# A change to a kernel

A Trainium2 kernel in raw Bass. Each change is traced through the code before it is run; then its result is given, and at the end why.

## The inputs

From the reference program:

~~~python
kernel_name = 'mk_conv_preact_d1_conv_nchw256_20b66c'
_drawn_inputs = setup_inputs
def setup_inputs(seed: int = 0):
    np.random.seed(seed)
    _w = jnp.asarray
    def _rec_inputs():
        import jax
        import jax.numpy as jnp
        _gk = jax.random.key(seed)
        x = -2.928e-05 + 0.1 * jax.random.normal(jax.random.fold_in(_gk, 1), (4, 256, 64, 64), jnp.float32)
        return x
    x = _rec_inputs()
    def _L0_conv_setup():
        import jax, jax.numpy as jnp
        import numpy as np
        B, C, H, W = (4, 256, 64, 64)
        CI = C // 2
        EPS = 1e-05
        key = jax.random.key(seed)
        ks = jax.random.split(key, 3)
        return {'x': jax.random.normal(ks[0], (B, C, H, W), dtype=jnp.float32) * 0.1, 'g_w': jax.random.normal(ks[1], (CI, C), dtype=jnp.float32) * 0.05, 'g_b': jnp.zeros((CI,), dtype=jnp.float32), 'W_w': jax.random.normal(ks[2], (C, CI), dtype=jnp.float32) * 0.05, 'W_b': jnp.zeros((C,), dtype=jnp.float32), 'gamma': jnp.ones((C,), dtype=jnp.float32), 'beta': jnp.zeros((C,), dtype=jnp.float32)}
    _L0_conv_all = _L0_conv_setup()
    _L0_conv_in = {k: v for k, v in _L0_conv_all.items() if k in ('g_w', 'g_b', 'W_w', 'W_b', 'gamma', 'beta', )}
    del _L0_conv_all
    return {
        "x": x,
        "L0_conv_g_w": _L0_conv_in["g_w"],
        "L0_conv_g_b": _L0_conv_in["g_b"],
        "L0_conv_W_w": _L0_conv_in["W_w"],
        "L0_conv_W_b": _L0_conv_in["W_b"],
        "L0_conv_gamma": _L0_conv_in["gamma"],
        "L0_conv_beta": _L0_conv_in["beta"],
    }
def setup_inputs(seed=0):
    import zlib
    import numpy as np
    out = dict(_drawn_inputs(seed))
    spreads = {'L0_conv_g_b': (0.0, 0.1),
     'L0_conv_W_b': (0.0, 0.1),
     'L0_conv_gamma': (1.0, 0.2),
     'L0_conv_beta': (0.0, 0.1)}
    factors = {}
    for name, (base, spread) in spreads.items():
        noise = np.random.default_rng([zlib.crc32(name.encode()), seed]).standard_normal(out[name].shape)
        drawn = base * np.exp(spread * noise) if base else spread * noise
        out[name] = jnp.asarray(drawn.astype(out[name].dtype))
    for name, factor in factors.items():
        out[name] = (out[name] * factor).astype(out[name].dtype)
    return out
~~~

## The kernel

This version passes the check below. Parts that the changes do not touch are left out, as marked.

~~~python
from contextlib import ExitStack
import concourse.bass as bass
from concourse import mybir
F32 = mybir.dt.float32
F32R = mybir.dt.float32r
ALU = mybir.AluOpType
ACT = mybir.ActivationFunctionType
AX = mybir.AxisListType
P = 128
B, C, N = 4, 256, 4096
CI = 128
K = C // P
W = 512
NB = N // W
T = W // P
TPB = NB * T
TILES = NB * TPB
# ... lines 18 to 20 left out
SLOTS = 8
LBUFS = 5
HIS, LOS = 3, 2
LAG = 2
# ... lines 25 to 28 left out
CHUNKS = [(j, c) for j in range(NB) for c in range(j, NB)]
CHUNK_NO = {jc: u for u, jc in enumerate(CHUNKS)}
SLOT = [0, 1, 2, 3, 4, 5, 6, 7,
# ... lines 32 to 38 left out
BEFORE = {u: max((v for v in range(u) if SLOT[v] == SLOT[u]), default=None) for u in range(len(CHUNKS))}
# ... lines 40 to 44 left out
def plan_tiles(j):
    first = j + 1 if turned_self(j, j) else j
# ... lines 47 to 54 left out
    left = [(0.06 + 0.84 * (q + 0.5) / nl, q // T, q % T) for q in range(nl)]
    if first > j:
        left += [((0.13 if j == 1 else 0.07) + 0.035 * q, j, q) for q in range(T)]
    return [(c, r) for _, c, r in sorted(right + left)]
ORDER = [plan_tiles(j) for j in range(NB)]
def tile(p):
    j, i = divmod(p, TPB)
    c, r = ORDER[j][i]
    return j, c, r, c < j or turned_self(j, c)
LEFT = [p for p in range(TILES) if tile(p)[3]]
NLEFT = len(LEFT)
RIGHT = [p for p in range(TILES) if not tile(p)[3]]
# ... lines 67 to 79 stand in the diff
    return j * TPB + ORDER[j].index((c, T - 1))
def plan_products():
    at = {}
    for j in range(1, NB):
        n = T * (NB - j)
        steps = range((j - 1) * TPB, (j - 1) * TPB + 25)
        where = [s for s in steps if not tile(s)[3]]
        more = [s for s in steps if tile(s)[3]]
# ... lines 88 to 91 left out
        for q in range(n):
            c, t = j + q // T, q % T
            u = CHUNK_NO[j, c]
            step = where[q * len(where) // n]
            if BEFORE[u] is not None:
                step = max(step, last_use(BEFORE[u]) + 1 + (t // 2 if j == 1 else t))
# ... lines 98 to 108 left out
def plan_exps():
    at = {}
    for j, c in CHUNKS:
# ... lines 112 to 114 left out
        for t in range(T):
            step = j * TPB + ORDER[j].index((c, 0)) - 7 + t
            at[j, c, t] = max(step, min(merged, j * TPB - LAG - 1)) if j else max(step, FIRST_EXP)
    return at
EXP_STEP = plan_exps()
# ... lines 120 to 124 left out
SPILLS = {k: [u for u, (j, c) in enumerate(CHUNKS) if c > j and SLOT[u] == k] for k in range(SLOTS)}
LAST_IN_SLOT = {k: max(u for u in range(len(CHUNKS)) if SLOT[u] == k) for k in range(SLOTS)}
X_AT = (NB - 2) * TPB
STATS_AT = X_AT + 8
GROUP_AT = STATS_AT + NB
XN_AT = GROUP_AT + 4
# ... lines 131 to 140 stand in the diff
            buf.append(None)
# ... lines 142 to 170 stand in the diff
FQ = 4
FW = N // FQ
PIECES = [(b, q) for b in range(B) for q in range(FQ)]
FIN_AT = {X_AT + 2 + 3 * q: (True, 2, q) for q in range(FQ)}
LAST_PRODUCT = max(max(PRODUCT_STEP.values()), SLOT_USE[0], SLOT_USE[1])
FIN_ORDER = [(True, q // FQ, q % FQ) for q in range(2 * FQ)] + [(False, q // FQ, q % FQ) for q in range(2 * FQ)]
FIN_AT |= {LAST_PRODUCT + 2 + 5 * n // 2: piece for n, piece in enumerate(FIN_ORDER)}
assert min(s for s, piece in FIN_AT.items() if piece[:2] == (False, 1)) > max(SLOT_USE[2], SLOT_USE[3]) + 1
# ... lines 179 to 186 left out
        if more and s in NEXT_G_AT:
# ... lines 188 to 199 left out
def nonlocal_block(nc, x, wg, bg, ww, vec, out):
# ... lines 201 to 204 left out
    with ExitStack() as ctx:
        def sb(name, shape, dt=F32):
            return ctx.enter_context(nc.sbuf_tensor(name, shape, dt))
        def psum(name, shape):
            return ctx.enter_context(nc.psum_tensor(name, shape, F32))
        def sem(name):
            return ctx.enter_context(nc.semaphore(name))
        with ExitStack() as scope:
# ... lines 213 to 216 left out
            gh = scoped("gh", [P, NB, T, CI])
            gl = scoped("gl", [P, NB, T, CI])
        fx_a = sb("fx_a", [P, K, N])
        fx_b = sb("fx_b", [P, K, N])
        fy_c = sb("fy_c", [P, N])
        fy_d = sb("fy_d", [P, N])
        ring = sb("ring", [P, SLOTS, T, W])
        xraw = ring[:, SLOTS // 2:, :, :].rearrange("p s t w -> p (s t w)").rearrange("p (k n) -> p k n", k=K)
        fx = [fx_a, fx_b, xraw, fx_a]
        fy = [ring[:, 0:2, :, :].rearrange("p s t w -> p (s t w)"),
              ring[:, 2:4, :, :].rearrange("p s t w -> p (s t w)"),
# ... lines 228 to 233 stand in the diff
        lacc = sb("lacc", [P, W])
        maxrow = sb("maxrow", [P, W])
        yn = sb("yn", [P, W])
# ... lines 237 to 243 stand in the diff
        bgb = sb("bgb", [P, CI])
        vecs = sb("vecs", [P, 3, K])
        bst = sb("bst", [P, K, NB, 6])
        mv = sb("mv", [P, K, 2])
        gst = sb("gst", [P, 4, K])
        neghalf = sb("neghalf", [P, K])
        gnp = sb("gnp", [P, B, 2, K])
        rowm = sb("rowm", [P, T, NB])
# ... lines 252 to 265 left out
        lps = bank[:, 6, :]
        sps = bank[:, 7, :]
# ... lines 268 to 285 left out
        gh_made = sem("gh_made")
        gl_made = sem("gl_made")
# ... lines 288 to 290 left out
        max_own = sem("max_own")
        max_made = sem("max_made")
# ... lines 293 to 299 stand in the diff
        turned = sem("turned")
        hi_made = sem("hi_made")
        lo_made = sem("lo_made")
# ... lines 303 to 309 stand in the diff
        inverse_spread = sem("inverse_spread")
        inverse_taken = sem("inverse_taken")
# ... lines 312 to 319 left out
        fin_x = [sem(f"fin_x{b}") for b in range(B - 1)]
        fin_x_last = [sem(f"fin_x_last{q}") for q in range(FQ)]
        fin_y = [sem(f"fin_y{b}") for b in range(B)]
# ... lines 323 to 328 left out
        def spill_count(n, u):
            mine = SPILLS[SLOT[u]]
            return n * (16 * len(mine)) + 16 * (mine.index(u) + 1)
        def left_at(w):
            j, c, row, _ = tile(LEFT[w])
# ... lines 334 to 340 stand in the diff
        def _(sp):
            def load_x(n, q):
                k, cut = divmod(q, X_CUTS)
                cols = slice(cut * (N // X_CUTS), (cut + 1) * (N // X_CUTS))
                sp.dma_start(xraw[:, k, cols], xd[bass.ds(n, 1), :, k, cols].rearrange("b p n -> p (b n)")
                             ).then_inc(x_in[q], 16)
            def send(n, u):
                sp.wait_ge(f_taken, n * NPROD + PRODUCT_NO[(*CHUNKS[u], T - 1)] + 1)
                sp.dma_start(spill[pair(*CHUNKS[u])], ring[:, SLOT[u], :, :]).then_inc(spilled[SLOT[u]], 16)
# ... lines 350 to 363 stand in the diff
                sp.dma_start(yd[bass.ds(b, 1), :, j * W:(j + 1) * W].rearrange("b p w -> p (b w)"), yn[:, :]
                             ).then_inc(y_stored, 16)
            def load_final(is_x, b, q):
                cols = slice(q * FW, (q + 1) * FW)
                if is_x:
                    sp.dma_start(fx[b][:, :, cols], xd[b, :, :, cols]
                                 ).then_inc(fin_x[b] if b < B - 1 else fin_x_last[q], 16)
                else:
                    sp.dma_start(fy[b][:, cols], yd[b, :, cols]).then_inc(fin_y[b], 16)
# ... lines 373 to 378 stand in the diff
                    if LOAD_STEP[w] == s:
                        load_left(b, w)
                for u in SPILLS_AT.get(s, []):
                    send(b, u)
                if more and s - 1 in NEXT_PRODUCTS:
                    j, c, t = NEXT_PRODUCTS[s - 1]
                    if c > j and t == T - 1:
                        send(b + 1, CHUNK_NO[j, c])
                j, i = divmod(s, TPB)
                if j >= 1 and i == SCALE_AT + LATE[j - 1] + 1:
                    store_y(b, j - 1)
                if tail and s == SCALE_AT + LATE[NB - 1] + 1:
                    store_y(b - 1, NB - 1)
                if not more and s in FIN_AT:
                    is_x, n, q = FIN_AT[s]
                    if q == 0:
# ... lines 395 to 400 stand in the diff
                            sp.wait_ge(y_stored, (B - 1) * (16 * NB))
                    load_final(is_x, n, q)
            for q in range(K * X_CUTS):
                load_x(0, q)
            sp.dma_start(wraw, wg.rearrange("(k p) c -> p k c", p=P)).then_inc(consts_in, 16)
            sp.dma_start(wwt[:, :], ww).then_inc(consts_in, 16)
            sp.dma_start(bgb[:, :], bg.partition_broadcast(P)).then_inc(consts_in, 16)
            sp.dma_start(vecs[:, :, :], vec).then_inc(consts_in, 16)
            for u in SPILLS_AT[-1]:
                send(0, u)
            for s in range(HEAD):
                step(0, s, True)
            with sp.Fori(0, B - 1) as b:
                for s in range(HEAD, TILES):
                    step(b, s, True)
                for s in range(HEAD):
                    step(b + 1, s, True, tail=True)
            for s in range(HEAD, TILES):
# ... lines 419 to 424 stand in the diff
            for q in range(FQ):
                load_final(False, 3, q)
            for f, (b, q) in enumerate(PIECES):
                cols = slice(q * FW, (q + 1) * FW)
                sp.wait_ge(fin_added, f + 1)
                sp.dma_start(outd[b, :, :, cols], fx[b][:, :, cols]
                             ).then_inc(fin_out if b > 0 else fin_out_first[q], 16)
                if b == 1:
                    sp.wait_ge(fin_out_first[q], 16)
                    load_final(True, B - 1, q)
            sp.wait_ge(fin_out, 16 * (B - 1) * FQ)
        @block.gpsimd
        def _(pool):
# ... lines 438 to 440 left out
            def make_xl(n, c):
                cols = slice(c * W, (c + 1) * W)
                pool.wait_ge(xh_made, n * NB + c + 1)
                nc.gpsimd.tensor_tensor(xl[:, :, cols], xraw[:, :, cols], xh[:, :, cols].bitcast(F32),
# ... lines 445 to 452 stand in the diff
                for w in range(NLEFT):
                    if more and w == AHEAD[GROUP_AT + 2]:
                        rstd(b + 1)
                    for c in range(NB):
                        if more and w == AHEAD[XN_AT + c]:
                            make_xl(b + 1, c)
                    for s, c in NEXT_G_AT.items():
                        if more and w == AHEAD[s]:
                            make_gl(b + 1, c)
                    j = tile(LEFT[w])[0]
                    if w == LEFT_OF[j][0]:
                        pool.wait_ge(maxrow_made, b * (NB - 1) + j)
                    if LEFT_BUF[w] is not None:
                        mine = LOADS[LEFT_BUF[w]]
                        pool.wait_ge(loaded[LEFT_BUF[w]], b * (16 * len(mine)) + 16 * (mine.index(w) + 1))
                    nc.gpsimd.tensor_tensor(left_at(w), left_at(w), maxrow[:, :],
# ... lines 469 to 475 stand in the diff
            nc.gpsimd.affine_select(out=ident[:, :], in_=ident[:, :], compare_op=ALU.not_equal, fill=1.0, base=0,
                                    pattern=[[-1, P]], channel_multiplier=1)
# ... lines 478 to 489 left out
            with pool.Fori(0, B - 1) as b:
                image(b, True)
            image(B - 1, False)
# ... lines 493 to 495 left out
        def _(act):
            def make_xh(n, c):
# ... lines 498 to 507 stand in the diff
                    act.wait_ge(max_made, b * NB + j + 1)
                    if c > j:
                        act.wait_ge(spilled[SLOT[u]], spill_count(b, u))
                nc.scalar.activation(ring[:, SLOT[u], t, :], ring[:, SLOT[u], t, :], ACT.Exp,
                                     bias=nmax[:, j % 2, t:t + 1], accum_out=rsum[:, j % 2, t, c:c + 1]
                                     ).then_inc(right_exp, 1)
            def take_maxrow(b, j):
                act.wait_ge(rows_made, b * (NB - 1) + j)
                if j > 1:
                    act.wait_ge(left_sub, b * NLEFT + LEFT_OF[j][0])
                nc.scalar.copy(maxrow[:, :], sps).then_inc(maxrow_made, 1)
# ... lines 519 to 538 stand in the diff
                    act.wait_ge(wy_made, b * (K * NB) + K * j)
                    act.wait_ge(y_stored, b * (16 * NB) + 16 * j)
# ... lines 541 to 548 stand in the diff
                    act.wait_ge(wy_made, b * (K * NB))
# ... lines 550 to 562 stand in the diff
                if more and s - TILES in EXPS_AT:
# ... lines 564 to 574 stand in the diff
                    make_xh(b + 1, s - XN_AT)
            act.wait_ge(consts_in, 16 * 4)
            nc.scalar.copy(wgh[:, :, :], wraw).then_inc(wg_hi, 1)
            for c in range(NB):
                make_xh(0, c)
            for c in NEXT_G_AT.values():
                make_gh(0, c, first=True)
            for s in range(FIRST_EXP, 0):
                for x3 in EXPS_AT[s]:
                    exp_right(0, *x3)
                if s + LAG >= 0:
                    split_hi(0, s + LAG, first=True)
            for s in range(HEAD):
                step(0, s, True, first=True)
            with act.Fori(0, B - 1) as b:
                for s in range(HEAD, TILES):
                    step(b, s, True)
                for s in range(HEAD):
# ... lines 593 to 599 stand in the diff
                if b == B - 1:
                    act.wait_ge(fin_x_last[q], 16)
                elif q == 0:
                    act.wait_ge(fin_x[b], 16 * FQ)
                for k in range(K):
                    px = fx[b][:, k, q * FW:(q + 1) * FW]
                    last = nc.scalar.activation(px, px, ACT.Identity,
                                                scale=gnp[:, b, 1, k:k + 1], bias=shift[:, b, k:k + 1])
                last.then_inc(fin_scaled, 1)
        @block.vector
        def _(dve):
            def count_x(n, i):
# ... lines 612 to 614 left out
                for cc in (c, c + 1):
                    last = nc.vector.bn_stats(bst[:, k, cc, :], xraw[:, k, cc * W:(cc + 1) * W])
                last.then_inc(counted, 1)
            def group(n, stage):
                if stage == 0:
                    dve.wait_ge(counted, n * NB + NB)
                    nc.vector.memset(gst[:, 3, :], 0.0)
                    for k in range(K):
                        last = nc.vector.bn_aggr(mv[:, k, :], bst[:, k, :, :])
                    last.then_inc(gn_in, 1)
                elif stage == 1:
                    dve.wait_ge(gn_avg, n * 2 + 1)
                    nc.vector.tensor_copy(gst[:, 0, :], sps[:, 0:K]).then_inc(gn_own, 1)
                    dve.wait_ge(gn_own, n * 3 + 1)
                    nc.vector.tensor_tensor(gst[:, 1, :], mv[:, :, 0], gst[:, 0, :], ALU.subtract).then_inc(gn_own, 1)
# ... lines 630 to 633 left out
                elif stage == 2:
                    dve.wait_ge(gn_avg, n * 2 + 2)
                    nc.vector.tensor_scalar(gst[:, 2, :], sps[:, K:2 * K], GN_EPS, None, ALU.add).then_inc(gn_var, 1)
# ... lines 637 to 642 left out
            def make_xn(n, c):
                cols = slice(c * W, (c + 1) * W)
                for k in range(K):
                    last = nc.vector.tensor_scalar(xraw[:, k, cols], xraw[:, k, cols], gst[:, 0, k:k + 1],
                                                   gst[:, 3, k:k + 1], ALU.subtract, ALU.mult)
# ... lines 648 to 661 stand in the diff
                u = CHUNK_NO[j, c]
                if t == 0:
                    if BEFORE[u] is not None:
                        dve.wait_ge(tile_used, n * TILES + last_use(BEFORE[u]) + 1)
                    else:
                        if before:
                            dve.wait_ge(tile_used, n * TILES + SLOT_USE[u] + 1 - TILES)
                        if u >= SLOTS // 2:
                            dve.wait_ge(xl_made, n * NB + NB)
                dve.wait_ge(f_made, n * NPROD + s + 1)
                src = fps[:, s % 2, :]
                last = nc.vector.tensor_scalar(ring[:, SLOT[u], t, :], src, 1.0, None, ALU.mult, ALU.max,
                                               accum_out=rowm[:, t, c:c + 1])
                if c > j:
                    cm = colmax[:, c - 1, :]
                    if j == 0 and t == 0:
                        last = nc.vector.tensor_copy(cm, src)
                    else:
                        if t > 0:
                            dve.wait_ge(f_taken, n * NPROD + s)
                        last = nc.vector.tensor_tensor(cm, src, cm, ALU.max)
                last.then_inc(f_taken, 1)
            def merge_max(n, j):
# ... lines 685 to 690 left out
                else:
                    nc.vector.tensor_reduce(mx[:, 0, :], rowm[:, :, j:], AX.X, ALU.max)
                    dve.wait_ge(cols_made, n * (NB - 1) + j)
                    nc.vector.tensor_reduce(mx[:, 1, :], sps.rearrange("p (t c) -> p t c", t=T),
                                            AX.X, ALU.max).then_inc(max_own, 1)
                    dve.wait_ge(max_own, steps + 2 * j)
                    nc.vector.tensor_tensor(own_max, mx[:, 0, :], mx[:, 1, :], ALU.max).then_inc(max_own, 1)
# ... lines 698 to 717 stand in the diff
                first = j + 1 if turned_self(j, j) else j
                nc.vector.tensor_reduce(lsum[:, :], rsum[:, j % 2, :, first:], AX.X, ALU.add).then_inc(right_summed, 1)
            def invert(b, j):
                dve.wait_ge(right_summed, b * NB + j + 1)
                if j > 0:
                    dve.wait_ge(left_summed, b * (NB - 1) + j)
                    nc.vector.tensor_tensor(lsum[:, :], lps[:, 0:2 * T].rearrange("p (t o) -> p t o", o=2)[:, :, 0],
# ... lines 725 to 727 left out
            def scale(b, j):
                dve.wait_ge(inverse_taken, b * NB + j + 1)
                nc.vector.tensor_tensor(yn[:, :], yps[:, j % 2, :], yn[:, :], ALU.mult).then_inc(y_made, 1)
            def count_wy(b, j, h):
                dve.wait_ge(wy_made, b * (K * NB) + K * j + h + 1)
                nc.vector.bn_stats(bns[:, h, bass.ds(b * NB + j, 1), :].rearrange("p n s -> p (n s)"), sps
# ... lines 734 to 740 stand in the diff
                    add_bias(b, G_AT[p - 1], first)
                if more and p - 1 in NEXT_G_AT:
                    add_bias(b + 1, NEXT_G_AT[p - 1])
                if j >= 1 and i == INVERT_AT + LATE[j - 1]:
                    invert(b, j - 1)
                if more and 0 <= p - GROUP_AT < 4:
# ... lines 747 to 776 left out
            nc.vector.tensor_tensor(wgl[:, :, :], wraw, wgh[:, :, :].bitcast(F32), ALU.subtract).then_inc(wg_lo, 1)
# ... lines 778 to 797 left out
            dve.wait_ge(wy_counted, B * K * NB)
            for k in range(K):
                last = nc.vector.bn_aggr(bnmv[:, k, :], bns[:, k, :, :])
            last.then_inc(bn_own, 1)
# ... lines 802 to 810 left out
            nc.vector.tensor_tensor(bnp[:, 2, :], vecs[:, 2, :], bnp[:, 2, :], ALU.subtract).then_inc(bn_own, 1)
# ... lines 812 to 814 left out
            for b in range(B):
                last = nc.vector.tensor_tensor(shift[:, b, :], bnp[:, 3, :], gnp[:, b, 0, :], ALU.subtract)
            last.then_inc(bn_ready, 1)
            for f, (b, q) in enumerate(PIECES):
                dve.wait_ge(fin_scaled, f + 1)
                dve.wait_ge(fin_wy, f + 1)
                for k in range(K):
                    px = fx[b][:, k, q * FW:(q + 1) * FW]
                    wy = bank[:, 4 * (f % 2) + 2 * k:4 * (f % 2) + 2 * k + 2, :].rearrange("p a w -> p (a w)")
                    last = nc.vector.scalar_tensor_tensor(out=px, in0=wy, scalar=bnp[:, 1, k:k + 1], in1=px,
                                                          op0=ALU.mult, op1=ALU.add)
                last.then_inc(fin_added, 1)
        @block.tensor
        def _(pe):
# ... lines 829 to 835 left out
            def multiply(n, j, c, t, first=False):
# ... lines 837 to 844 left out
                for k in range(K):
                    nc.tensor.matmul(dst, xh[:, k, rows], xh[:, k, cols], start=(k == 0), stop=False)
                    nc.tensor.matmul(dst, xh[:, k, rows], xl[:, k, cols], start=False, stop=False)
                    last = nc.tensor.matmul(dst, xl[:, k, rows], xh[:, k, cols], start=False, stop=(k == K - 1))
                last.then_inc(f_made, 1)
            def make_g(b, c, first=False):
# ... lines 851 to 854 left out
                for r in range(T):
                    rows = slice(c * W + r * P, c * W + (r + 1) * P)
                    dst = sps[:, r * CI:(r + 1) * CI]
                    for k in range(K):
                        nc.tensor.matmul(dst, xh[:, k, rows], wgh[:, k, :], start=(k == 0), stop=False)
                        nc.tensor.matmul(dst, xh[:, k, rows], wgl[:, k, :], start=False, stop=False)
                        last = nc.tensor.matmul(dst, xl[:, k, rows], wgh[:, k, :], start=False, stop=(k == K - 1))
                last.then_inc(g_made, 1)
            def turn(b, p, first=False):
                j, c, r, left = tile(p)
                if left:
                    return
# ... lines 867 to 875 stand in the diff
                                               ring[:, k, t, r * P:(r + 1) * P], ident[:, :])
                last.then_inc(turned, 1)
            def attend(b, p, first=False):
                j, c, r, left = tile(p)
                i = p % TPB
# ... lines 881 to 901 stand in the diff
                image = n - order[at][0]
                ahead, kind, j, h = order[at - 1] if at else (0, "g", 0, LAST_HEAD_G)
# ... lines 904 to 906 left out
                elif kind == "cols":
                    pe.wait_ge(max_made, n * NB + j + 1)
                elif kind == "rows":
# ... lines 910 to 916 left out
            def turn_cols(b, j):
                shared_free(b, "cols", j)
                pe.wait_ge(f_taken, b * NPROD + PRODUCT_NO[j - 1, j, T - 1] + 1)
                for t in range(T):
                    last = nc.tensor.transpose(sps[:, t * P:(t + 1) * P], colmax[:, j - 1, t * P:(t + 1) * P],
                                               ident[:, :])
                last.then_inc(cols_made, 1)
            def spread_rows(b, j):
                shared_free(b, "rows", j)
                for t in range(T):
                    last = nc.tensor.matmul(sps[:, t * P:(t + 1) * P], rmax[:, j % 2, t:t + 1].broadcast_to([P, P]),
# ... lines 928 to 942 stand in the diff
                pe.wait_ge(inverted, b * NB + j + 1)
                for t in range(T):
                    last = nc.tensor.matmul(lps[:, t * P:(t + 1) * P], linv[:, t:t + 1].broadcast_to([P, P]),
                                            ident[:, :], start=True, stop=True)
                last.then_inc(inverse_spread, 1)
# ... lines 948 to 952 left out
            def step(b, p, more, tail=False, first=False):
# ... lines 954 to 1008 left out
            for f, (b, q) in enumerate(PIECES):
                if f == 0:
                    pe.wait_ge(wy_counted, B * K * NB)
# ... lines 1012 to 1015 left out
                for k in range(K):
                    for h in range(FW // W):
                        last = nc.tensor.matmul(bank[:, 4 * (f % 2) + 2 * k + h, :], wwt[:, k * P:(k + 1) * P],
                                                fy[b][:, q * FW + h * W:q * FW + (h + 1) * W], start=True, stop=True)
                last.then_inc(fin_wy, 1)
_INS = ("x", "wg", "bg", "ww", "vec")
def kernel(x, L0_conv_g_w, L0_conv_g_b, L0_conv_W_w, L0_conv_W_b, L0_conv_gamma, L0_conv_beta):
# ... lines 1023 to 1029 stand in the diff
        wg=np.ascontiguousarray(np.transpose(L0_conv_g_w)),
        bg=np.ascontiguousarray(L0_conv_g_b),
        ww=np.ascontiguousarray(np.transpose(L0_conv_W_w)),
# ... lines 1033 to 1036 left out
    out = nc.dram_tensor("out_dram", (B, C, N), F32, kind="ExternalOutput").ap()
# ... lines 1038 to 1040 left out
~~~

## The check

Each version is built for the chip and then run in the instruction-level simulator with its race detector on. The run must end, and the outputs must be finite and agree with the reference within bounds. A version can fail by a data race, a semaphore race, a deadlock, NaN or inf, wrong values, a read of memory that it has not written, or a refusal by the build. The simulator fills memory that was never written with NaN and refuses most reads of bytes that still belong to an earlier tile.

## Change 1, to the kernel above

~~~diff
--- before.py
+++ after.py
@@ -67,13 +67,17 @@
 LEFT_NO = {p: w for w, p in enumerate(LEFT)}
 RIGHT_NO = {p: n for n, p in enumerate(RIGHT)}
 LEFT_OF = {j: [w for w, p in enumerate(LEFT) if p // TPB == j] for j in range(1, NB)}
-PE_SUMS = (NB - 2, NB - 1)
-ADDED = [w for w, p in enumerate(LEFT) if p // TPB not in PE_SUMS]
-NADD = len(ADDED)
-HI_BUF = [p % HIS for p in range(TILES - 1)] + [1]
-HI_BEFORE = [max(q for q in range(p - 2 * HIS, p) if HI_BUF[q % TILES] == HI_BUF[p]) for p in range(TILES)]
-ADDS_AT = [[w for w in ADDED if min(LEFT[w] + 1, (LEFT[w] // TPB + 1) * TPB - 1) == p] for p in range(TILES)]
-IN_PSUM = [p for p in range(TILES) if not tile(p)[3] or p // TPB in PE_SUMS]
+FULL = range(3, NB)
+SPLIT = [p for p in range(TILES) if not (tile(p)[3] and p // TPB in FULL)]
+SPLIT_NO = {p: n for n, p in enumerate(SPLIT)}
+NSPLIT = len(SPLIT)
+assert NSPLIT % LOS == 0
+HI_BUF = [n % HIS for n in range(NSPLIT)]
+HI_BEFORE = [max(q for q in range(n - 2 * HIS, n) if HI_BUF[q % NSPLIT] == HI_BUF[n]) for n in range(NSPLIT)]
+def split_tile(n):
+    return SPLIT[n % NSPLIT] + n // NSPLIT * TILES
+ADDS_AT = [[w for w in range(NLEFT) if min(LEFT[w] + 1, (LEFT[w] // TPB + 1) * TPB - 1) == p] for p in range(TILES)]
+IN_PSUM = [p for p in range(TILES) if not tile(p)[3]]
 PSUM_NO = {p: n for n, p in enumerate(IN_PSUM)}
 def last_use(u):
     j, c = CHUNKS[u]
@@ -131,10 +135,20 @@
 NEXT_AT = XN_AT + 4
 NEXT_PRODUCTS = {NEXT_AT + q: x for q, x in enumerate(PRODUCTS[:T * NB])}
 assert max(NEXT_PRODUCTS) + 1 < TILES + FIRST_EXP
-SPARE_FROM, SPARE_TO = last_use(LAST_IN_SLOT[0]) + 1, NEXT_AT
+INVERT_AT, TAKE_AT, SCALE_AT, WY_AT = 0, 1, 2, (5, 9)
+LATE = [1] * NB
+G_AT = {T * (c - 1) - 1: c for c in range(2, NB)}
+NEXT_G_AT = {TILES - 16 + 4 * c: c for c in range(2)}
+assert all(s > p for s, c in NEXT_G_AT.items() for p in range(TILES) if tile(p)[1] <= c)
+SPARE_ROWS = [(h, c) for c in range(NB - 1) for h in range(2)]
+SPARE_FROM = {c: max(p for p in SPLIT if tile(p)[1] == c) + 1 for c in range(NB - 1)}
+SPARE_TO = {c: NEXT_G_AT.get(c, TILES + 2) for c in range(NB - 1)}
+NBUFS = LBUFS + len(SPARE_ROWS)
+LEAD = 12
 def plan_buffers():
-    free = [0] * LBUFS + [SPARE_FROM] * T
-    held = [None] * (LBUFS + T)
+    free = [0] * LBUFS + [SPARE_FROM[c] for _, c in SPARE_ROWS]
+    until = [TILES + 2] * LBUFS + [SPARE_TO[c] for _, c in SPARE_ROWS]
+    held = [None] * NBUFS
     buf, before, step = [], [], []
     for w, p in enumerate(LEFT):
         if turned_self(*tile(p)[:2]):
@@ -142,29 +156,22 @@
             before.append(None)
             step.append(None)
             continue
-        spare = p - 9 >= SPARE_FROM and p < SPARE_TO
-        k = min(range(LBUFS + (T if spare else 0)), key=lambda k: (free[k], k))
+        k = min((k for k in range(NBUFS) if p + 2 <= until[k]), key=lambda k: (max(free[k], p - LEAD), k))
         buf.append(k)
         before.append(held[k])
-        step.append(max(p - 9, free[k]))
+        step.append(max(p - LEAD, free[k]))
         held[k] = w
-        free[k] = p + (-1 if w >= NADD else 2)
+        free[k] = p + 2
     return buf, before, step
 LEFT_BUF, LEFT_BEFORE, LOAD_STEP = plan_buffers()
-LOADS = {k: [w for w in range(NLEFT) if LEFT_BUF[w] == k] for k in range(LBUFS + T)}
+LOADS = {k: [w for w in range(NLEFT) if LEFT_BUF[w] == k] for k in range(NBUFS)}
+SPARE_LAST = {c: max(w for w in range(NLEFT) if LEFT_BUF[w] is not None and LEFT_BUF[w] >= LBUFS
+                     and SPARE_ROWS[LEFT_BUF[w] - LBUFS][1] == c) for c in NEXT_G_AT.values()}
 SLOT_USE = [last_use(LAST_IN_SLOT[k]) for k in range(SLOTS)]
-SLOT_USE[0] = max(LEFT[w] for w in range(NLEFT) if LEFT_BUF[w] is not None and LEFT_BUF[w] >= LBUFS)
-assert all(EXP_STEP[tile(LEFT[w])[1], tile(LEFT[w])[0], 0] < LEFT[LEFT_BEFORE[w]] - LAG
-           for w in range(NLEFT) if LEFT_BEFORE[w] is not None)
 SPILLS_AT = {}
 for _u, (_j, _c) in enumerate(CHUNKS):
     if _c > _j:
         SPILLS_AT.setdefault(TAKE_STEP.get((_j, _c, T - 1), -1), []).append(_u)
-INVERT_AT, TAKE_AT, SCALE_AT, WY_AT = 0, 1, 2, (5, 9)
-LATE = [int(j + 1 not in PE_SUMS) for j in range(NB)]
-G_AT = {T * (c - 1) - 1: c for c in range(2, NB)}
-NEXT_G_AT = {TILES - 16 + 4 * c: c for c in range(2)}
-assert all(s > p for s, c in NEXT_G_AT.items() for p in range(TILES) if tile(p)[1] <= c)
 MAXROW_AT = {min(max(ROWS_STEP[j] + 2, LEFT[LEFT_OF[j - 1][-1]] - 1 if j > 1 else 0), LEFT[LEFT_OF[j][0]] - LAG - 1): j
              for j in range(1, NB)}
 AHEAD = {s: min(w for w, p in enumerate(LEFT) if p > s + 6) for s in range(GROUP_AT + 2, max(NEXT_G_AT) + 1)}
@@ -228,6 +235,7 @@
               fy_c, fy_d]
         wraw = ring[:, 0, 0, 0:K * CI].rearrange("p (k c) -> p k c", k=K)
         colmax = sb("colmax", [P, NB - 1, W])
+        gf = sb("gf", [P, NB, T, CI])
         lbuf = sb("lbuf", [P, LBUFS, W])
         phi = sb("phi", [P, HIS, W], F32R)
         plo = sb("plo", [P, LOS, W], F32R)
@@ -237,7 +245,6 @@
         ident = sb("ident", [P, P])
         gavg = sb("gavg", [P, P])
         ones = sb("ones", [P, 2])
-        onesr = sb("onesr", [P, P], F32R)
         wgh = sb("wgh", [P, K, CI], F32R)
         wgl = sb("wgl", [P, K, CI], F32R)
         wwt = sb("wwt", [P, C])
@@ -293,7 +300,7 @@
         rows_made = sem("rows_made")
         maxrow_made = sem("maxrow_made")
         spilled = [sem(f"spilled{k}") for k in range(SLOTS)]
-        loaded = [sem(f"loaded{k}") for k in range(LBUFS + T)]
+        loaded = [sem(f"loaded{k}") for k in range(NBUFS)]
         left_sub = sem("left_sub")
         left_exp = sem("left_exp")
         right_exp = sem("right_exp")
@@ -303,7 +310,6 @@
         left_added = sem("left_added")
         tile_used = sem("tile_used")
         right_summed = sem("right_summed")
-        row_taken = sem("row_taken")
         left_summed = sem("left_summed")
         summed = sem("summed")
         inverted = sem("inverted")
@@ -334,7 +340,10 @@
             if turned_self(j, c):
                 return ring[:, SLOT[CHUNK_NO[j, c]], row, :]
             k = LEFT_BUF[w]
-            return lbuf[:, k, :] if k < LBUFS else ring[:, 0, k - LBUFS, :]
+            if k < LBUFS:
+                return lbuf[:, k, :]
+            h, row = SPARE_ROWS[k - LBUFS]
+            return (fy_c, fy_d)[h][:, row * W:(row + 1) * W]
         def whole(p):
             return pps[:, PSUM_NO[p] % 2, :] if p in PSUM_NO else left_at(LEFT_NO[p])
         @block.sync
@@ -350,14 +359,12 @@
             def load_left(b, w):
                 j, i, r, _ = tile(LEFT[w])
                 v = LEFT_BEFORE[w]
-                if v is None and LEFT_BUF[w] < LBUFS:
-                    sp.wait_ge(spilled[SLOT[CHUNK_NO[i, j]]], spill_count(b, CHUNK_NO[i, j]))
-                elif v is None:
-                    sp.wait_ge(tile_used, b * TILES + SPARE_FROM)
-                elif v < NADD:
-                    sp.wait_ge(left_added, b * NADD + v + 1)
-                else:
-                    sp.wait_ge(left_exp, b * NLEFT + v + 1)
+                sp.wait_ge(spilled[SLOT[CHUNK_NO[i, j]]], spill_count(b, CHUNK_NO[i, j]))
+                if v is not None:
+                    sp.wait_ge(left_added, b * NLEFT + v + 1)
+                    sp.wait_ge(tile_used, b * TILES + LEFT[v] + 1)
+                elif LEFT_BUF[w] >= LBUFS:
+                    sp.wait_ge(tile_used, b * TILES + SPARE_FROM[SPARE_ROWS[LEFT_BUF[w] - LBUFS][1]])
                 sp.dma_start(left_at(w), spill[pair(i, j), :, r, :]).then_inc(loaded[LEFT_BUF[w]], 16)
             def store_y(b, j):
                 sp.wait_ge(y_made, b * NB + j + 1)
@@ -373,6 +380,7 @@
             def step(b, s, more, tail=False):
                 if more and s == X_AT:
                     sp.wait_ge(tile_used, b * TILES + max(SLOT_USE[k] for k in range(SLOTS // 2, SLOTS)) + 1)
+                    sp.wait_ge(left_added, b * NLEFT + LEFT_OF[NB - 3][-1] + 1)
                     for q in range(K * X_CUTS):
                         load_x(b + 1, q)
                 for w in range(NLEFT):
@@ -395,6 +403,7 @@
                         use = {(True, 2): SLOT_USE[4:8], (False, 0): SLOT_USE[0:2], (False, 1): SLOT_USE[2:4]}
                         if (is_x, n) in use:
                             sp.wait_ge(tile_used, b * TILES + max(use[is_x, n]) + 1)
+                            sp.wait_ge(left_added, b * NLEFT + LEFT_OF[NB - 3 if is_x else NB - 2][-1] + 1)
                         if is_x and n == 0:
                             sp.wait_ge(f_made, B * NPROD)
                         if not is_x and n == 0:
@@ -419,6 +428,7 @@
                 step(B - 1, s, False)
             store_y(B - 1, NB - 1)
             sp.wait_ge(tile_used, B * TILES)
+            sp.wait_ge(left_added, B * NLEFT)
             for q in range(FQ):
                 load_final(False, 2, q)
             sp.wait_ge(y_stored, 16 * B * NB)
@@ -445,8 +455,7 @@
                                         ALU.subtract).then_inc(xl_made, 1)
             def make_gl(b, c):
                 pool.wait_ge(gh_made, b * NB + c + 1)
-                nc.gpsimd.tensor_tensor(gl[:, c, :, :], lacc[:, :].rearrange("p (t c) -> p t c", t=T),
-                                        gh[:, c, :, :].bitcast(F32), ALU.subtract).then_inc(gl_made, 1)
+                nc.gpsimd.tensor_tensor(gl[:, c, :, :], gf[:, c, :, :], gh[:, c, :, :].bitcast(F32), ALU.subtract).then_inc(gl_made, 1)
             def image(b, more):
                 for c in range(len(NEXT_G_AT), NB):
                     make_gl(b, c)
@@ -469,7 +478,6 @@
                                             ALU.subtract).then_inc(left_sub, 1)
             nc.gpsimd.memset(neghalf[:, :], -0.5)
             nc.gpsimd.memset(ones[:, :], 1.0)
-            nc.gpsimd.memset(onesr[:, :].bitcast(F32), 1.0)
             nc.gpsimd.memset(ident[:, :], 0.0)
             nc.gpsimd.memset(gavg[:, :], 1.0 / GROUP).then_inc(zeroed, 1)
             pool.wait_ge(zeroed, 1)
@@ -498,10 +506,16 @@
                 act.wait_ge(xn_made, n * NB + c + 1)
                 nc.scalar.copy(xh[:, :, c * W:(c + 1) * W], xraw[:, :, c * W:(c + 1) * W]).then_inc(xh_made, 1)
             def make_gh(b, c, first=False):
-                if c in NEXT_G_AT.values() and not first:
-                    act.wait_ge(tile_used, (b - 1) * TILES + max(p for p in range(TILES) if tile(p)[1] == c) + 1)
+                if not first:
+                    if c in SPARE_LAST:
+                        used = max([p for p in range(TILES) if tile(p)[1] == c] + [LEFT[SPARE_LAST[c]]])
+                        act.wait_ge(tile_used, (b - 1) * TILES + used + 1)
+                        act.wait_ge(left_added, (b - 1) * NLEFT + SPARE_LAST[c] + 1)
+                    elif c == len(NEXT_G_AT):
+                        act.wait_ge(tile_used, b * TILES)
+                        act.wait_ge(left_added, b * NLEFT)
                 act.wait_ge(g_added, b * NB + c + 1)
-                nc.scalar.copy(gh[:, c, :, :], lacc[:, :].rearrange("p (t c) -> p t c", t=T)).then_inc(gh_made, 1)
+                nc.scalar.copy(gh[:, c, :, :], gf[:, c, :, :]).then_inc(gh_made, 1)
             def exp_right(b, j, c, t):
                 u = CHUNK_NO[j, c]
                 if t == 0:
@@ -519,20 +533,16 @@
             def exp_left(b, p):
                 w = LEFT_NO[p]
                 act.wait_ge(left_sub, b * NLEFT + w + 1)
-                if p in PSUM_NO:
-                    act.wait_ge(lo_made, b * TILES + IN_PSUM[PSUM_NO[p] - 2] + 1)
-                nc.scalar.activation(whole(p), left_at(w), ACT.Exp).then_inc(left_exp, 1)
+                nc.scalar.activation(left_at(w), left_at(w), ACT.Exp).then_inc(left_exp, 1)
             def split_hi(b, p, first=False):
                 if tile(p)[3]:
                     act.wait_ge(left_exp, b * NLEFT + LEFT_NO[p] + 1)
                 else:
                     act.wait_ge(turned, b * (TILES - NLEFT) + RIGHT_NO[p] + 1)
-                if HI_BEFORE[p] >= 0 or not first:
-                    act.wait_ge(tile_used, b * TILES + HI_BEFORE[p] + 1)
-                nc.scalar.copy(phi[:, HI_BUF[p], :], whole(p)).then_inc(hi_made, 1)
-            def take_sums(b, j):
-                act.wait_ge(tile_used, b * TILES + LEFT[LEFT_OF[j][-1]] + 1)
-                nc.scalar.copy(lacc[0:1, :], lps[0:1, :]).then_inc(row_taken, 1)
+                n = SPLIT_NO[p]
+                if HI_BEFORE[n] >= 0 or not first:
+                    act.wait_ge(tile_used, b * TILES + split_tile(HI_BEFORE[n]) + 1)
+                nc.scalar.copy(phi[:, HI_BUF[n], :], whole(p)).then_inc(hi_made, 1)
             def take_inverse(b, j):
                 act.wait_ge(inverse_spread, b * NB + j + 1)
                 if j > 0:
@@ -541,8 +551,6 @@
                 nc.scalar.copy(yn[:, :], lps).then_inc(inverse_taken, 1)
             def step(b, s, more, tail=False, first=False):
                 j, i = divmod(s, TPB)
-                if tail and s == 0:
-                    take_sums(b - 1, NB - 1)
                 if tail and s == TAKE_AT + 1:
                     take_inverse(b - 1, NB - 1)
                 if tail and s == HEAD - 1:
@@ -550,13 +558,11 @@
                     act.wait_ge(y_stored, b * (16 * NB))
                 if s in MAXROW_AT:
                     take_maxrow(b, MAXROW_AT[s])
-                if s + LAG + 1 in LEFT_NO and s + LAG + 1 not in PSUM_NO:
+                if s + LAG + 1 in LEFT_NO:
                     exp_left(b, s + LAG + 1)
-                if s + LAG in LEFT_NO and s + LAG in PSUM_NO:
-                    exp_left(b, s + LAG)
-                if s + LAG < TILES:
+                if s + LAG in SPLIT_NO:
                     split_hi(b, s + LAG, first)
-                elif more:
+                elif more and s + LAG >= TILES:
                     split_hi(b + 1, s + LAG - TILES)
                 for x3 in EXPS_AT[s]:
                     exp_right(b, *x3)
@@ -564,11 +570,9 @@
                     for x3 in EXPS_AT[s - TILES]:
                         exp_right(b + 1, *x3)
                 if s - 1 in G_AT:
-                    make_gh(b, G_AT[s - 1])
+                    make_gh(b, G_AT[s - 1], first)
                 if more and s - 1 in NEXT_G_AT:
                     make_gh(b + 1, NEXT_G_AT[s - 1])
-                if j in PE_SUMS and i == TPB - 1 and j < NB - 1:
-                    take_sums(b, j)
                 if j >= 1 and i == TAKE_AT + LATE[j - 1]:
                     take_inverse(b, j - 1)
                 if more and 0 <= s - XN_AT < NB:
@@ -593,7 +597,6 @@
                     step(b + 1, s, True, tail=True)
             for s in range(HEAD, TILES):
                 step(B - 1, s, False)
-            take_sums(B - 1, NB - 1)
             take_inverse(B - 1, NB - 1)
             act.wait_ge(bn_ready, 1)
             for f, (b, q) in enumerate(PIECES):
@@ -648,14 +651,7 @@
                 last.then_inc(xn_made, 1)
             def add_bias(n, c, first=False):
                 dve.wait_ge(g_made, n * NB + c + 1)
-                if c == len(NEXT_G_AT) and not first:
-                    dve.wait_ge(left_summed, n * (NB - 1))
-                elif c > 0:
-                    dve.wait_ge(gl_made, n * NB + c)
-                elif not first:
-                    dve.wait_ge(left_summed, n * (NB - 1) - 1)
-                nc.vector.tensor_tensor(lacc[:, :].rearrange("p (t c) -> p t c", t=T),
-                                        sps.rearrange("p (t c) -> p t c", t=T),
+                nc.vector.tensor_tensor(gf[:, c, :, :], sps.rearrange("p (t c) -> p t c", t=T),
                                         bgb[:, :].unsqueeze(1).broadcast_to([P, T, CI]), ALU.add).then_inc(g_added, 1)
             def take_f(n, j, c, t, before=True):
                 s = PRODUCT_NO[j, c, t]
@@ -698,20 +694,20 @@
                     dve.wait_ge(max_own, steps + 2 * j + 1)
                 nc.vector.tensor_scalar(nmax[:, j % 2, :], own_max, -1.0, None, ALU.mult).then_inc(max_made, 1)
             def split_lo(b, p, first=False):
-                dve.wait_ge(hi_made, b * TILES + p + 1)
-                if p >= LOS or not first:
-                    dve.wait_ge(tile_used, b * TILES + p - LOS + 1)
-                nc.vector.tensor_tensor(plo[:, p % LOS, :], whole(p), phi[:, HI_BUF[p], :].bitcast(F32),
+                n = SPLIT_NO[p]
+                dve.wait_ge(hi_made, b * NSPLIT + n + 1)
+                if n >= LOS or not first:
+                    dve.wait_ge(tile_used, b * TILES + split_tile(n - LOS) + 1)
+                nc.vector.tensor_tensor(plo[:, n % LOS, :], whole(p), phi[:, HI_BUF[n], :].bitcast(F32),
                                         ALU.subtract).then_inc(lo_made, 1)
             def add_left(b, w):
+                dve.wait_ge(left_exp, b * NLEFT + w + 1)
                 if w == LEFT_OF[LEFT[w] // TPB][0]:
-                    if w == 0:
-                        dve.wait_ge(gl_made, b * NB + NB)
-                    else:
+                    if w > 0:
                         dve.wait_ge(left_summed, b * (NB - 1) + LEFT[w] // TPB - 1)
                     nc.vector.tensor_copy(lacc[:, :], left_at(w)).then_inc(left_added, 1)
                 else:
-                    dve.wait_ge(left_added, b * NADD + w)
+                    dve.wait_ge(left_added, b * NLEFT + w)
                     nc.vector.tensor_tensor(lacc[:, :], left_at(w), lacc[:, :], ALU.add).then_inc(left_added, 1)
             def sum_right(b, j):
                 dve.wait_ge(right_exp, b * NEXP + LAST_EXP[j] + 1)
@@ -734,7 +730,8 @@
                                    ).then_inc(wy_counted, 1)
             def step(b, p, more, tail=False, first=False):
                 j, i = divmod(p, TPB)
-                split_lo(b, p, first)
+                if p in SPLIT_NO:
+                    split_lo(b, p, first)
                 for w in ADDS_AT[p]:
                     add_left(b, w)
                 if p - 1 in G_AT:
@@ -867,9 +864,9 @@
                 pe.wait_ge(right_exp, b * NEXP + max(EXP_NO[j, c, t] for t in range(T)) + 1)
                 n = PSUM_NO[p]
                 if n >= 2:
-                    pe.wait_ge(lo_made, b * TILES + IN_PSUM[n - 2] + 1)
+                    pe.wait_ge(lo_made, b * NSPLIT + SPLIT_NO[IN_PSUM[n - 2]] + 1)
                 elif not first:
-                    pe.wait_ge(lo_made, b * TILES + IN_PSUM[n - 2] + 1 - TILES)
+                    pe.wait_ge(lo_made, b * NSPLIT + SPLIT_NO[IN_PSUM[n - 2]] + 1 - NSPLIT)
                 k = SLOT[CHUNK_NO[j, c]]
                 for t in range(T):
                     last = nc.tensor.transpose(pps[:, n % 2, t * P:(t + 1) * P],
@@ -881,21 +878,21 @@
                 y = yps[:, j % 2, :]
                 if j == 0 and r == 0:
                     pe.wait_ge(gl_made, b * NB + c + 1)
-                pe.wait_ge(lo_made, b * TILES + p + 1)
+                if p in SPLIT_NO:
+                    pe.wait_ge(lo_made, b * NSPLIT + SPLIT_NO[p] + 1)
+                else:
+                    pe.wait_ge(left_exp, b * NLEFT + LEFT_NO[p] + 1)
                 if i == 0 and j != 1 and not first:
                     pe.wait_ge(y_made, b * NB + j - 1)
-                hi, lo = phi[:, HI_BUF[p], :], plo[:, p % LOS, :]
-                nc.tensor.matmul(y, gh[:, c, r, :], hi, start=(i == 0), stop=False)
+                begin, end = i == 0, i == TPB - 1
+                if p not in SPLIT_NO:
+                    nc.tensor.matmul(y, gf[:, c, r, :], left_at(LEFT_NO[p]), start=begin, stop=end).then_inc(tile_used, 1)
+                    return
+                n = SPLIT_NO[p]
+                hi, lo = phi[:, HI_BUF[n], :], plo[:, n % LOS, :]
+                nc.tensor.matmul(y, gh[:, c, r, :], hi, start=begin, stop=False)
                 nc.tensor.matmul(y, gl[:, c, r, :], hi, start=False, stop=False)
-                last = nc.tensor.matmul(y, gh[:, c, r, :], lo, start=False, stop=(i == TPB - 1))
-                if left and j in PE_SUMS:
-                    w = LEFT_NO[p]
-                    begin = w == LEFT_OF[j][0]
-                    if begin:
-                        pe.wait_ge(inverse_taken, b * NB + j)
-                    nc.tensor.matmul(lps, onesr[:, :], hi, start=begin, stop=False)
-                    last = nc.tensor.matmul(lps, onesr[:, :], lo, start=False, stop=(w == LEFT_OF[j][-1]))
-                last.then_inc(tile_used, 1)
+                nc.tensor.matmul(y, gh[:, c, r, :], lo, start=False, stop=end).then_inc(tile_used, 1)
             def shared_free(n, kind, j, h=0):
                 order = SHARED[not isinstance(n, int)]
                 at = next(q for q, use in enumerate(order) if use[1:] == (kind, j, h))
@@ -928,15 +925,10 @@
                                             ident[:, :], start=True, stop=True)
                 last.then_inc(rows_made, 1)
             def sum_left(b, j):
-                if j in PE_SUMS:
-                    pe.wait_ge(row_taken, b * len(PE_SUMS) + PE_SUMS.index(j) + 1)
-                    src, one = lacc[0:1, :], ones[0:1, :]
-                else:
-                    pe.wait_ge(left_added, b * NADD + LEFT_OF[j][-1] + 1)
-                    pe.wait_ge(inverse_taken, b * NB + j)
-                    src, one = lacc[:, :], ones[:, :]
+                pe.wait_ge(left_added, b * NLEFT + LEFT_OF[j][-1] + 1)
+                pe.wait_ge(inverse_taken, b * NB + j)
                 for t in range(T):
-                    last = nc.tensor.matmul(lps[:, 2 * t:2 * t + 2], src[:, t * P:(t + 1) * P], one,
+                    last = nc.tensor.matmul(lps[:, 2 * t:2 * t + 2], lacc[:, t * P:(t + 1) * P], ones[:, :],
                                             start=True, stop=True)
                 last.then_inc(left_summed, 1)
             def spread_inverse(b, j):
@@ -1023,7 +1015,7 @@
     import numpy as np
     import concourse.bacc as bacc
     from concourse.bass_utils import run_bass_kernel_spmd
-    nc = bacc.Bacc("TRN2", target_bir_lowering=False, num_devices=1)
+    nc = bacc.Bacc("TRN2", target_bir_lowering=False, num_devices=1, dynamic_dma_scratch_size=256)
     shape = np.shape(x)
     given = dict(
         x=np.ascontiguousarray(x).reshape(B, C, N),
~~~

### Trace

1. The hunks, in order.
   - Tables: `PE_SUMS`, `ADDED` and `NADD` go. `FULL`, `SPLIT`, `SPLIT_NO`, `split_tile` and a new `HI_BUF`/`HI_BEFORE` come in, and `IN_PSUM` holds right tiles only.
   - Buffers: the ring-slot-0 spares become 14 `SPARE_ROWS` (`fy_c`, `fy_d`, rows 0..6), lead 12, release at `p + 2`. `LATE` is all 1, and one assert and the `SLOT_USE[0]` override go.
   - Memory: `gf` is added, `onesr` removed, `loaded` has 19 semaphores, `row_taken` goes, and the DMA scratch becomes 256.
   - SP: the waits in `load_left`, plus extra `left_added` waits at `X_AT`, the final loads and the end.
   - Pool: `make_gl` reads `gf`. ACT: `make_gh` waits, `exp_left` in place, `split_hi` by split number, `take_sums` gone.
   - DVE: `add_bias` writes `gf` without its old waits; `split_lo` and `add_left` are recounted.
   - PE: `turn` is recounted, `attend` has an fp32 branch, and all row sums go through `lacc`.

2. Space. `gf` takes 8·4·128·4 = 16384 bytes per partition and `onesr` gives back 512, so growth is 15872. The Trainium skill's SBUF page puts the descriptor carveout at 16 KiB per partition; `dynamic_dma_scratch_size=256` frees 16384 − 256 = 16128 if it sets that carveout. The old kernel fitted, so this one has at least 256 bytes more slack. Every printed DMA is issued from `sp`, so Pool rings are not used there.

3. What do the spare rows overlay? The scope holds `gh` and `gl` (16 KiB each) and is followed by `fx_a`, `fx_b`, `fy_c`, `fy_d`. Lines 213-216 are left out. With `xh` and `xl` there at 32 KiB each, `fy_c` row c is `gh[:, c]` and `fy_d` row c is `gl[:, c]`, as `SPARE_FROM` assumes.

4. Is a row free at its first load? Only SPLIT tiles read `gh`/`gl`, and `SPARE_FROM[c]` is one past the last SPLIT tile of c. The load waits `tile_used, b * TILES + SPARE_FROM[...]`. That count comes from PE matmuls, which the skill's TensorE page says complete in program order. PE had earlier waited `gl_made`, which covers the ACT and Pool writers.

5. Is a row free when the next image rewrites it? For c = 0, `NEXT_G_AT` is 240, so spare tiles satisfy p + 2 ≤ 240. ACT at step 241 waits `tile_used` for `SPARE_LAST` and `left_added, ... SPARE_LAST[c] + 1`. Pool writes `gl` after `gh_made`, so it inherits both. For c = 2, ACT waits `tile_used, b * TILES` and `left_added, b * NLEFT`; c = 3..7 follow on ACT. The last image ends with full `tile_used` and `left_added` waits before `fy[2]` and `fy[3]` load. Closed.

6. Reuse inside an image: the next load waits `left_added v + 1` and `tile_used LEFT[v] + 1`. A SPLIT tile's readers in `split_hi` and `split_lo` precede `lo_made`, hence `tile_used`; a FULL tile is read by PE, and left tiles of both kinds by `add_left`. Both are covered. Across images, a first `lbuf` load waits only for `spilled`. Its step is at least 32 − 12 = 20, while SP at tail step 4 ran `store_y(b - 1, 7)`, waiting for the last `y_made`. That follows the last row sum and product. Closed.

7. Can the new `spilled` wait block SP before its own send? A tile of block j uses chunk (i, j) with i < j. The product must precede block i's maximum, so its send lies before about step 32(j−1), while the load is at 32j−12 or later. For i = 0 the send is in the previous image, or in `SPILLS_AT[-1]`. No cycle. The deleted assert served loads that skipped this wait; all now make it.

8. `phi` counters at the wrap. FULL has 12+16+20+24+28 = 100 strict left tiles, plus 4 for each turned diagonal. `sum_right` reduces `rsum[..., first:]`, so block 7 cannot be turned. The definition of `turned_self` is left out. If blocks 3..6 are turned, NSPLIT = 140, even, and the last buffer is 139 % 3 = 1. Split 0 then reuses split 138's buffer and split 1 reuses 139's, a distance of two. The old override `+ [1]` gave the same distance: tile 1 reused tile 255's. `split_tile(-1)` gives `SPLIT[139] - 256`, which is right. A middle trip, n = 70, waits for n = 67.

9. `plo`: NSPLIT is asserted even, so n % 2 alternates across images and `split_tile(n - LOS)` names the former holder. `hi_made` and `lo_made` advance NSPLIT per image on both sides; `turn` subtracts NSPLIT for its first two. ACT's `elif more and s + LAG >= TILES` splits tiles 0 and 1 of the next image, both SPLIT since block 0 has no FULL tile.

10. `gf` lifetime: DVE writes it after `g_made`, a PE increment later in order than the previous image's attends. For c = 0, 1 the assert `s > p` places every reader first. The old ACT and Pool readers precede `gl_made`, which PE had waited for. The first read of row c on PE follows the `gl_made` wait, itself behind `g_added`. Both fp32 operands come from SBUF and the output stays in one bank; `begin` and `end` still open and close the group.

11. `lacc`: w = 0 has no `left_summed` wait. Could PE still be reading the previous image's sums? DVE's `invert(b-1, 7)` at the tail waited `left_summed` before DVE reaches block 1. For w > 0 the wait on block j−1 is printed. `add_left` now waits `left_exp`, which replaces the ordering formerly given by `split_lo`. In block 6, first trip, DVE waits for sum 5, and what PE waits for there, the additions and `inverse_taken` for block 4, comes earlier.

12. Ring readers: diagonal tiles of block 6 are now read by `add_left`. Slot rewrites by `take_f` are on DVE after those additions, and the `left_added` wait in the next `add_left` comes between. Final loads of slots 0..3 wait `left_added` through block 6, enough because block 7 is unturned. The `X_AT` load waits through block 5; whether a block-6 diagonal sits in slots 4..7 depends on the left-out `SLOT` list.

13. Does the (False, 0) load stall SP before left loads it needs? It is at `LAST_PRODUCT + 22`, and block 7's products lie at 192 or later, so at 214 or later. Block 6's last left tile sits near 221, its load near 209. The remaining assert on (False, 1) depends on left-out numbers.

14. Forecast: no printed line leaves an access open. The riskiest new access is a left tile loaded into a dead `gh`/`gl` row, closed by `SPARE_FROM` at its start and by the `tile_used` and `left_added` waits in `make_gh` at its end. The remaining doubt is in the slot list and the schedule. The version is expected to pass.

Verdict before the run: it passes the check (chance of passing: 80 in 100).

### Result

The version deadlocked.

~~~text
DeadlockException: Deadlock detected!
simulate(): machine quiescent with 10 timeline(s) still parked — deadlock:
  Core 0: ACT waits for PE, PE waits for ACT.
  The program has branches, so an instruction said to be still to come may never run.
  Core 0: ACT is stuck at I-4317 (RegisterAlu, just before kernel.py:518): tile_used (Sem164) is 245 and must be >= 249. PE I-10690 (Matmult, kernel.py:895) adds 1 on each pass of its loop, and PE is stuck in that loop at I-14185; 499 more instructions would add to it.
  Core 0: PE is stuck at I-14185 (Matmult, kernel.py:889): left_exp (Sem158) is 125 and must be >= 126. ACT I-2841 (Activation, kernel.py:536) adds 1 on each pass of its loop, and ACT is stuck in that loop at I-4317; 271 more instructions would add to it.
  Core 0: PL is stuck at I-2227 (TensorTensor, kernel.py:458): gh_made (Sem121) is 8 and must be >= 9. ACT I-2648 (TensorCopy, kernel.py:518) adds 1 on each pass of its loop, and ACT is stuck in that loop at I-4317; 11 more instructions would add to it.
  Core 0: SP is stuck at I-1143 (DMACopy, kernel.py:358): f_taken (Sem124) is 173 and must be >= 176. DVE I-5710 (TensorTensor, kernel.py:678) adds 1 on each pass of its loop, and DVE is stuck in that loop at I-8434; 247 more instructions would add to it.
  Core 0: DVE is stuck at I-8434 (EventSemaphore, just before kernel.py:711): left_exp (Sem158) is 125 and must be >= 126. ACT I-2841 (Activation, kernel.py:536) adds 1 on 
~~~

## Trying a fix

ACT waits for `tile_used` 249 and holds 245; PE at tile 245 waits for `left_exp` 126. `gh_made` is 8, so ACT is in `make_gh` for row 0 of the next image, run at ACT step 241. Its exponential for tile 245 follows at step 245 - LAG - 1 = 242. The count 249 means `used` = 248, yet the assert keeps row 0's readers below 240, so it comes from `LEFT[SPARE_LAST[0]]`. `NEXT_G_AT` maps step to row, {240: 0, 244: 1}; the change's `NEXT_G_AT.get(c, TILES + 2)` looks up a row, always misses and gives 258. Rows 0 and 1 thus take tiles beyond their rewrite. The repair gives these rows limits 240 and 244; weakening the `make_gh` wait would instead expose live data. The other printed uses of the table are the right way round.

~~~diff
--- before.py
+++ after.py
@@ -143,5 +143,5 @@
 SPARE_ROWS = [(h, c) for c in range(NB - 1) for h in range(2)]
 SPARE_FROM = {c: max(p for p in SPLIT if tile(p)[1] == c) + 1 for c in range(NB - 1)}
-SPARE_TO = {c: NEXT_G_AT.get(c, TILES + 2) for c in range(NB - 1)}
+SPARE_TO = {c: TILES + 2 for c in range(NB - 1)} | {c: s for s, c in NEXT_G_AT.items()}
 NBUFS = LBUFS + len(SPARE_ROWS)
 LEAD = 12
~~~

Row 0 now holds tiles up to 238 and row 1 up to 242, so `make_gh` at steps 241 and 245 waits for at most 240 and 244 tiles, whose exponentials ACT has already issued. Late tiles keep five `lbuf` rows and ten spare rows, enough for lead 12 plus two steps of holding. No space is added. The main risk is a later fault at the image wrap or in the final loads, which the deadlock had hidden. Chance of passing: 82 in 100.

The patched version passed the check.

The pass confirms that the limits 240 and 244 cure the fault; the patched version was not run on a chip. The patch gives up only tiles on rows 0 and 1 that run past those steps, and keeps the rest of the change. The try says "Rows 0 and 1 thus take tiles beyond their rewrite"; the message shows this for row 0 alone.

## Why change 1 failed

The deciding rule is the code's: a wait must not need an increment that depends on a later instruction of the same engine. Before the change `SPARE_TO` was the step `NEXT_AT`, the spares lay in ring slot 0, and `make_gh` waited only for tiles of its own c, which the assert on `NEXT_G_AT` keeps earlier. A chip would hang as well: the Trainium skill's PSUM page states that ScalarE's queue is strict FIFO.

The trace in hindsight. Step 5 failed: "For c = 0, `NEXT_G_AT` is 240, so spare tiles satisfy p + 2 ≤ 240." It took the intended value without evaluating `.get(0)` on the printed dict. Step 5 then checked `make_gh` only for the safety of the bytes, never for whether ACT could reach the awaited count from its own step.

The printed code was enough to find the wrong limit: any tile from 245 on in a c = 0 row makes ACT wait for a tile whose `exp_left` comes later on ACT. That such a tile is placed there depends on the tile order, part of which is left out; the message confirms it.

The forecast in step 14 is false for the same reason: the `make_gh` wait that it named does protect the bytes, but it is the one that blocks. Step 7 looked for a cycle only on SP. The counts in steps 8 and 9 do not bear on the failure, and the patched version passes with them as they are.

To carry over. When a plan table bounds buffer reuse, evaluate its dict lookup by key with real numbers. For each new in-order wait, compare the step of the awaited work with the step at which the waiting engine must feed it.
